# A change to a kernel

A Trainium2 kernel in raw Bass. Each change is traced through the code before it is run; then its result is given, and at the end why.

## The inputs

From the reference program:

~~~python
kernel_name = 'mk_adaln_attn_ffn_d2_seqx_r8_f1a274'
~~~

The reference program's inputs, by name, type and shape:

~~~text
x: float32 [4, 256, 256]
fside_BxSxS_0: float32 [4, 256, 256]
cond_512: float32 [4, 64]
L0_cond_w: float32 [256]
L0_cond_u: float32 [256]
L0_attn_Wq: float32 [256, 256]
L0_attn_Wk: float32 [256, 256]
L0_attn_Wv: float32 [256, 256]
L0_attn_Wo: float32 [256, 256]
L0_cond2_w: float32 [256]
L0_cond2_u: float32 [256]
L0_ffn_w1: float32 [1024, 256]
L0_ffn_g1: float32 [256]
L0_ffn_w2: float32 [1024, 256]
L0_ffn_g2: float32 [256]
L0_ffn_w3: float32 [256, 1024]
L0_ffn_g3: float32 [1024]
L1_cond_w: float32 [256]
L1_cond_u: float32 [256]
L1_attn_in_proj_w: float32 [1344, 256]
L1_attn_conv_w: float32 [768, 4]
L1_attn_conv_b: float32 [768]
L1_attn_dt_bias: float32 [64]
L1_attn_A_log: float32 [64]
L1_attn_D: float32 [64]
L1_attn_norm_w: float32 [512]
L1_attn_out_proj_w: float32 [256, 512]
L1_cond2_w: float32 [256]
L1_cond2_u: float32 [256]
L1_ffn_w_gate: float32 [8, 256]
L1_ffn_w1: float32 [8, 704, 256]
L1_ffn_w2: float32 [8, 256, 704]
L1_ffn_w3: float32 [8, 704, 256]
~~~

## The kernel

This version passes the check below. Parts that the changes do not touch are left out, as marked.

~~~python
import concourse.bass as bass
from concourse import mybir
from contextlib import ExitStack
from math import exp
P = 128
B, T, D = 4, 256, 256
N = B * T
CT = D // P
NT = N // P
HALF = 512
NCH = N // HALF
NH, HD = 16, 16
# ... lines 13 to 20 left out
HG = SH // 4
PROJ = DIN + DIN + 2 * NS + SH
NE, FF = 8, 704
BLK = N * 2 // P + NE - 1
# ... lines 25 to 35 stand in the diff
    FR = mybir.dt.float32r
    ALU = mybir.AluOpType
    ACT = mybir.ActivationFunctionType
    X = mybir.AxisListType.X
    with ExitStack() as ctx:
        def sb(name, shape, dt=F):
            return ctx.enter_context(nc.sbuf_tensor(name, shape, dt))
        def sem(name):
            return ctx.enter_context(nc.semaphore(name))
        ARENA = 30 * 1024
        arena_at = (nc.sbuf_base + 31) // 32 * 32
        arena = sb("arena", [P, ARENA])
# ... lines 48 to 53 left out
        R = sb("R", [P, 4, NCH, CT * HALF])
        ident = sb("ident", [P, P])
        identb = sb("identb", [P, P], BF)
        ones = sb("ones", [P, P])
        negmask = sb("negmask", [P, P], BF)
# ... lines 59 to 65 left out
        iota = sb("iota", [P, NE])
# ... lines 67 to 153 left out
        st = [arena[:, 29 * K + 512 * i:29 * K + 512 * (i + 1)] for i in range(2)]
        anegb = sb("anegb", [P, SH])
        anegj = sb("anegj", [P, HG])
        def placed(name, words, shape, dt):
# ... lines 158 to 184 stand in the diff
        top = sb("top", [P, NT, NE])
        tix = sb("tix", [P, NT, NE], U32)
# ... lines 187 to 205 stand in the diff
            return PS[:, i, 0:n]
# ... lines 207 to 227 stand in the diff
            def done(ins, name=own):
                count[name] = count.get(name, 0) + 1
                ins.then_inc(S[name], 1)
                eng.wait_ge(S[name], count[name])
# ... lines 232 to 234 left out
        def _(sp):
            def load(dst, src, group):
                sp.dma_start(dst, src).then_inc(ld[group], 16)
# ... lines 238 to 245 left out
            for n, m in (("ident", ident), ("negmask", negmaskf), ("ugt", ugt), ("tri", tri),
                         ("step", step), ("iota", iota)):
                load(m[:], a[n], "const")
            load(wqkvo, a["wqkvo"], "attn")
            load(hmask[:], a["hmask"], "attn")
# ... lines 251 to 288 stand in the diff
            def gate_add(i, k):
                c = i % 2
                g, nf, nb, df, db = sums[i == 1]
# ... lines 292 to 306 left out
            pool.wait_ge(ld["attn"], 32)
            pool.wait_ge(S["act_q"], 4)
            def masked(u):
                i, g = divmod(u, 4)
                if u >= QRING:
                    pool.wait_ge(S["pe_sc"], u - QRING + 1)
# ... lines 313 to 332 left out
            pool.wait_ge(S["dve_scale"], 1)
            pool.wait_ge(S["pool_z2"], 2)
            for c in range(2):
                pool.tensor_tensor(zs[c][1], zz[c][1], per_token(iscale[:, 1, :], c, D), ALU.mult).then_inc(S["pool_zs"], 1)
            for i in range(NT):
                pool.wait_ge(S["dve_h"], 2 * i + 2)
                pool.tensor_tensor(z3[:, i, :], hh[i % 2], gb[:, 2 * D:2 * D + H], ALU.mult).then_inc(S["pool_z3"], 1)
            def steps(i):
                if i >= 1:
                    pool.wait_ge(S["pe_seg"], 2 * i)
                pool.tensor_tensor(stp, dAj[:, i, :, :].unsqueeze(3).broadcast_to([P, NC, HG, Q]),
                                   step[:].unsqueeze(1).unsqueeze(1).broadcast_to([P, NC, HG, Q]),
                                   ALU.mult).then_inc(S["pool_stp"], 1)
                if i >= 1:
                    pool.wait_ge(S["pe_e"], i)
                pool.tensor_copy(dAe.rearrange("p (h j q) -> p h j q", h=HG, j=4),
                                 dA[:, i, :].rearrange("p (j h) -> p h j", j=4).unsqueeze(3).broadcast_to([P, HG, 4, SP_]))\
                    .then_inc(S["pool_dae"], 1)
            pool.wait_ge(S["dve_A"], 6)
            pool.memset(xbd[0].rearrange("p c h j q -> p (c h j q)"), 0.0).then_inc(S["pool_zero"], 1)
            pool.wait_ge(S["dve_dt"], 2)
            pool.wait_ge(S["dve_ddt"], 1)
            steps(0)
            pool.wait_ge(S["pe_dt"], 1)
            pool.wait_ge(S["pe_gate"], 8)
            pool.wait_ge(S["pe_xbc"], 6)
            pool.memset(xbd[1].rearrange("p c h j q -> p (c h j q)"), 0.0).then_inc(S["pool_zero"], 1)
            pool.memset(xbd[2].rearrange("p c h j q -> p (c h j q)"), 0.0).then_inc(S["pool_zero"], 1)
            steps(1)
            for i in range(NT):
                pool.wait_ge(S["act_seg"], 2 * i + 2)
                pool.wait_ge(S["dve_gm"], i + 1)
                pool.tensor_tensor(lm[i % MRING], lm[i % MRING], gm.unsqueeze(2).broadcast_to([P, NC, HG, Q]), ALU.mult)\
# ... lines 366 to 387 stand in the diff
            sc = nc.scalar
            LN_EXP = "natural_log_exp_and_others"
            sc.preload_act_table(ACT.Sigmoid)
            act.wait_ge(S["pe_cond"], 1)
            sc.activation(tf[:], bank(7, B), ACT.Sigmoid).then_inc(S["act_cond"], 1)
            sc.preload_act_table_set(LN_EXP)
            act.wait_ge(ld["small"], 64)
            done(sc.activation(ew[:], wu[:, :, 0, :], ACT.Exp))
            sc.activation(ew[:], ew[:], ACT.Exp, scale=-1.0).then_inc(S["act_exw"], 1)
            for ct in range(CT):
                act.wait_ge(S["dve_fmin"], ct + 1)
                sc.activation(ek[:, ct, :], ek[:, ct, :], ACT.Exp).then_inc(S["act_ek"], 1)
# ... lines 400 to 407 left out
            def reciprocal_guess(i):
# ... lines 409 to 411 left out
                sc.activation(db, db, ACT.Exp, scale=-1.0).then_inc(S["act_guess"], 1)
            bonus(0)
            bonus(1)
            act.wait_ge(ld["ffn"], 48)
# ... lines 416 to 419 left out
            def sigmoid_x(m, c):
                act.wait_ge(ld["x"], 16)
                if m:
                    act.wait_ge(S["dve_x"], [0, 4, X_ATT + 4, X_FFN + 2][m] + c * [0, 4, 4, 2][m])
                sc.activation(A[:, :, c * HALF:(c + 1) * HALF], xT[:, :, c * HALF:(c + 1) * HALF], ACT.Sigmoid)\
                    .then_inc(S["act_sg"], 1)
# ... lines 426 to 435 left out
            for i in range(4):
                act.wait_ge(S["pe_q"], i + 1)
                sc.activation(qT[:, i % 2, (i // 2) * HALF:(i // 2 + 1) * HALF], bank(i % 2), ACT.Copy,
                              scale=HD ** -0.5).then_inc(S["act_q"], 1)
# ... lines 440 to 542 left out
            def conv_start(k):
                act.wait_ge(S["pe_xbc"], k + 1)
                n = XBC_BANK[k]
                done(sc.activation(xc[:, k, :], PSB[:, n * HALF:(n + 2) * HALF], ACT.Identity,
                                   scale=convw[:, k, 3:4], bias=convb[:, k:k + 1]), "act_cv")
# ... lines 548 to 553 left out
            for k in range(6):
# ... lines 555 to 559 left out
                act.wait_ge(S["dve_cv"], k + 1)
                sc.activation(xc[:, k, :], xc[:, k, :], ACT.Silu).then_inc(S["act_xc"], 1)
            def squares(i):
                act.wait_ge(S["dve_hg"], i + 1)
                tok = slice(i * P, (i + 1) * P)
                sc.activation(xc[:, 0:XT, tok], ya[:, :, tok], ACT.Square).then_inc(S["act_hg2"], 1)
            for i in range(NT):
                if i >= MRING:
                    act.wait_ge(S["pe_yd"], i - MRING + 1)
                for h in range(2):
                    act.wait_ge(S["pe_seg"], 2 * i + h + 1)
                    sc.activation(lm[i % MRING].rearrange("p c h t -> p (c h t)")[:, h * K:(h + 1) * K], PSB[:, 0:2 * HALF],
                                  ACT.Exp).then_inc(S["act_seg"], 1)
                act.wait_ge(S["pe_e"], i + 1)
                if i >= 2:
                    act.wait_ge(S["dve_yo"], i - 1)
                sc.activation(es[i % 2], bank(2), ACT.Exp).then_inc(S["act_e"], 1)
                act.wait_ge(S["pe_tok"], i + 1)
                tok = slice(i * P, (i + 1) * P)
                for k in range(XT):
                    sc.activation(xc[:, k, tok], xc[:, k, tok], ACT.Copy, scale=dskip[:, k:k + 1]).then_inc(S["act_skip"], 1)
# ... lines 581 to 584 left out
            def root_of_half(c):
                act.wait_ge(S["dve_v2"], c + 1)
                sc.activation(rsb, rsb, ACT.Sqrt).then_inc(S["act_sq2"], 1)
# ... lines 588 to 633 stand in the diff
            v = nc.vector
            dve.wait_ge(ld["f"], 16)
            for ct in range(CT):
                done(v.tensor_scalar(ek[:, ct, :], fT[:, ct, :], 30.0, None, ALU.min), "dve_fmin")
# ... lines 638 to 644 left out
            dve.wait_ge(ld["small"], 64)
# ... lines 646 to 653 left out
            def gate_step(i, k):
# ... lines 655 to 658 left out
                if k == 0:
                    four = [P, CT, B // NCH, T]
# ... lines 661 to 682 left out
            def gate(m, c):
                dve.wait_ge(S["act_sg"], 2 * m + c + 1)
                a_ = A[:, :, c * HALF:(c + 1) * HALF]
                done(v.tensor_tensor(a_, a_, R[:, m, c, :].rearrange("p (a n) -> p a n", a=CT), ALU.mult), "dve_A")
# ... lines 687 to 694 left out
                done(v.tensor_tensor(wtmp[:], wtmp[:], wsc[:], ALU.mult), "dve_ln")
            def keys_values(c):
                for mt in range(CT):
                    dve.wait_ge(S["pe_k"], CT * c + mt + 1)
                    done(v.tensor_copy(kT[:, mt, c * HALF:(c + 1) * HALF], bank(2 + mt)), "dve_k")
                for i in range(4 * c, 4 * c + 4):
                    dve.wait_ge(S["pe_v"], i + 1)
                    done(v.tensor_copy(vv[:, i, :, 0:HD], bank(4 + i % 4, D).rearrange("p (h d) -> p h d", h=NH)), "dve_v")
# ... lines 703 to 720 left out
            def ternary(w):
                dve.wait_ge(S["act_tanh"], w + 1)
                done(v.tensor_scalar(wter[:, w, :], R[:, 1 + w].rearrange("p c n -> p (c n)"), MAGIC, MAGIC,
                                     ALU.add, ALU.subtract), "dve_tern")
            done(v.memset(vv[:, :, :, HD:VW], 1.0))
# ... lines 726 to 733 stand in the diff
                sl = xT[:, :, i * P:(i + 1) * P]
                done(v.tensor_tensor(sl, sl, PS[:, 7, 256:512].rearrange("p (a n) -> p a n", a=CT), ALU.add), "dve_x")
            def normalise(i):
                dve.wait_ge(S["pe_z"], 4 * (i + 1))
                zp = PS[:, 6, 0:NH * VW].rearrange("p (h d) -> p h d", h=NH)
                done(v.reciprocal(rinv[:, i % 2, :], zp[:, :, HD]))
                if i >= 2:
                    dve.wait_ge(S["pe_zt"], i - 1)
                done(v.tensor_tensor(zn[i % 2].rearrange("p (h d) -> p h d", h=NH), zp[:, :, 0:HD],
                                     rinv[:, i % 2, :].unsqueeze(2).broadcast_to([P, NH, HD]), ALU.mult), "dve_zn")
            for u in range(32):
# ... lines 745 to 747 left out
                dve.wait_ge(S["pe_sc"], u + 1)
                if u >= 2:
                    dve.wait_ge(S["act_exp"], 4 * (u - 1))
                src = PSB[:, 2 * (u % 2) * HALF:(2 * (u % 2) + 2) * HALF].rearrange("p (j s) -> p j s", j=4)
                done(v.tensor_reduce(nmx[:, u % 2, :], src[:, :, 0:P * (tt + 1)], X, ALU.max, negate=True), "dve_max")
# ... lines 753 to 780 left out
            done(v.tensor_scalar(msq[:], ss[:], 1.0 / D, 1e-8, ALU.mult, ALU.add), "dve_var")
# ... lines 782 to 791 left out
            done(v.scalar_tensor_tensor(iscale[:], ipeak[:], 127.0, r1, ALU.mult, ALU.mult), "dve_scale")
# ... lines 793 to 803 left out
                done(v.tensor_tensor(sl, sl, PS[:, 5, 0:256].rearrange("p (a n) -> p a n", a=2), ALU.add), "dve_x")
# ... lines 805 to 820 left out
                    done(v.tensor_scalar(msq3[:, t], ss3[:, t], 1.0 / H, 1e-8, ALU.mult, ALU.add), "dve_var3")
# ... lines 822 to 827 left out
                    done(v.scalar_tensor_tensor(iscale3[:, t], iscale3[:, t], 127.0, rms3[:, t], ALU.mult, ALU.mult), "dve_scale3")
# ... lines 829 to 848 left out
            done(v.tensor_tensor(dA, dt, anegb[:].unsqueeze(1).broadcast_to([P, NT, SH]), ALU.mult), "dve_dt")
# ... lines 850 to 859 left out
                    done(v.tensor_tensor(ddt, dt, t1.rearrange("p (i h) -> p i h", i=NT), ALU.mult), "dve_ddt")
# ... lines 861 to 877 left out
                    done(v.tensor_tensor(hjp(xdd[i % 2]), hjp(xt), nat(ddt[:, i, :]), ALU.mult), "dve_tok")
# ... lines 879 to 898 left out
                done(v.tensor_tensor(st[n], st[n], bank(7), ALU.add), "dve_s")
            def mean_of_half(c):
                dve.wait_ge(S["pe_var"], c + 1)
                done(v.tensor_scalar(rsb, bank(c), 1.0 / DIN, 1e-5, ALU.mult, ALU.add), "dve_v2")
# ... lines 903 to 905 left out
            def gated(i):
                yt = ya[:, :, i * P:(i + 1) * P]
                dve.wait_ge(S["pe_yd"], i + 1)
                done(v.tensor_tensor(yt, yo[i % 2].rearrange("p (a n) -> p a n", a=XT),
                                     bank(6).rearrange("p (a n) -> p a n", a=XT), ALU.add), "dve_y")
                dve.wait_ge(S["act_skip"], 4 * (i + 1))
                done(v.tensor_tensor(yt, yt, xc[:, 0:XT, i * P:(i + 1) * P], ALU.add))
                done(v.tensor_tensor(yt, yt, sg[:, :, i * P:(i + 1) * P], ALU.mult), "dve_hg")
# ... lines 914 to 916 left out
            for i in range(NT):
                for c in range(NC):
                    state(i, c)
                    if i % 2 and c == NC - 1 and i + 1 < NT:
                        dve.wait_ge(S["pe_yo"], 4 * i + 3)
# ... lines 922 to 926 left out
                dve.wait_ge(S["pe_yo"], 4 * (i + 1))
                dve.wait_ge(S["act_e"], i + 1)
                done(v.tensor_tensor(yo[i % 2], es[i % 2], bank(3), ALU.mult), "dve_yo")
# ... lines 930 to 933 left out
            def finish(ch):
                for mt in range(CT):
                    k = 2 * ch + mt
                    dve.wait_ge(S["pe_op"], k + 1)
# ... lines 938 to 1016 stand in the diff
            def acc(dst, pairs, name=None):
                for n, (l, r) in enumerate(pairs):
                    last = mm(dst, l, r, start=(n == 0), stop=(n == len(pairs) - 1))
                if name:
                    last.then_inc(S[name], 1)
                return last
            pe.wait_ge(ld["small"], 64)
# ... lines 1024 to 1026 left out
            pe.wait_ge(ld["attn"], 32)
            pe.wait_ge(ld["const"], 6 * 16)
            for ch in range(NCH):
                pe.wait_ge(S["dve_A"], ch + 1)
                for mt in range(CT):
                    for qk in range(2):
                        if ch:
                            pe.wait_ge(S["act_q" if qk == 0 else "dve_k"], mt + 1)
# ... lines 1035 to 1038 left out
                for i in range(4 * ch, 4 * ch + 4):
                    if ch:
                        pe.wait_ge(S["dve_v"], i - 3)
                    acc(bank(4 + i % 4, D), [(A[:, kt, i * P:(i + 1) * P], wqkvo[:, 2, kt, :]) for kt in range(CT)], "pe_v")
            def scores(u):
# ... lines 1044 to 1046 left out
                if u >= 2:
                    pe.wait_ge(S["act_exp"], 4 * (u - 1))
# ... lines 1049 to 1270 left out
            for i in range(NT):
                for c in range(NC):
# ... lines 1273 to 1276 left out
                    pe.wait_ge(S["dve_tok"], i + 1)
                    pe.wait_ge(S["dve_s"], 8 * (i // 2) + 4 * (i % 2) + c + 1)
                    if i and c == 0:
                        pe.wait_ge(S["dve_yo"], i)
# ... lines 1281 to 1286 left out
                    last.then_inc(S["pe_yo"], 1)
# ... lines 1288 to 1300 left out
            def logits(c):
                pe.wait_ge(S["dve_A"], 7 + c)
                for i in range(4 * c, 4 * c + 4):
                    acc(PS[:, c, (i % 4) * NE:(i % 4 + 1) * NE], [(A[:, kt, i * P:(i + 1) * P], wgate[:, kt, :]) for kt in range(CT)], "pe_lg")
            def token_rows(c):
                for i in range(4):
# ... lines 1307 to 1342 stand in the diff
                    pe.wait_ge(S["act_xbt"], b)
                else:
                    pe.wait_ge(S["act_xtok"], 1)
                for k in range(CT):
                    last = nc.tensor.transpose(PS[:, 6, k * P:(k + 1) * P], xin[:, b % RING, k * P:(k + 1) * P], ident[:])
                last.then_inc(S["pe_xbt"], 1)
            def up_block(b):
                w, u = ring[:, b % RING, :], 3 * (b % 2)
                pe.wait_ge(ld_ring[b % RING], 16 * (b // RING + 1))
                pe.wait_ge(S["act_xbt"], b + 1)
                if b >= 2:
                    pe.wait_ge(S["dve_hb"], b - 1)
                def tile(dst, t):
# ... lines 1356 to 1371 stand in the diff
                    pe.wait_ge(S["act_xtok"], 1)
                h = hb[b % 2]
                last = acc(bank(7, D), [(h[:, f * P:(f + 1) * P], w[:, f, :]) for f in range(5)]
                           + [(h[0:64, 640:768], w[0:64, 5, :])])
                last.then_inc(S["pe_y"], 1)
            turn_block(0)
            pe.wait_ge(S["act_xtok"], 2)
# ... lines 1379 to 1392 left out
def arrange(x):
    import numpy as np
    f4 = np.float32
# ... lines 1396 to 1399 left out
    def rows(v):
        return np.ascontiguousarray(np.broadcast_to(v, (P,) + v.shape))
# ... lines 1402 to 1425 left out
    def up(w):
        return w.transpose(0, 2, 1).reshape(NE, CT, P, FF)
    w1, w3 = up(x["L1_ffn_w1"]), up(x["L1_ffn_w3"])
    full = FF // P * P
    both = np.concatenate([w1[..., :full], w3[..., :full], w1[..., full:], w3[..., full:]], 3)
    dn = np.zeros((NE, FT * P, D), f4)
# ... lines 1432 to 1444 stand in the diff
    o["negmask"] = np.where(r[None, :] > r[:, None], -3.3e38, 0.0).astype(f4)
    same = (r[:, None] // Q) == (r[None, :] // Q)
    o["ugt"] = (same & (r[:, None] > r[None, :])).astype(f4)
    o["tri"] = (same & (r[:, None] <= r[None, :])).astype(f4)
    o["cones"] = np.ascontiguousarray(np.broadcast_to(((r[:, None] // Q) == np.arange(NC)[None, :])[:, :, None], (P, NC, P))).astype(f4)
    o["step"] = ((r[:, None] % Q) <= np.arange(Q)[None, :]).astype(f4)
    o["notfirst"] = rows((np.arange(T) > 0).astype(f4))
    o["hmask"] = ((r[:, None] // HD) == np.arange(8)[None, :]).astype(f4)
    o["iota"] = rows(np.arange(NE, dtype=f4))
    return {k: np.ascontiguousarray(v) for k, v in o.items()}
# ... lines 1455 to 1463 stand in the diff
    from concourse.bass_utils import run_bass_kernel_spmd
    arrays = arrange({k: np.asarray(v) for k, v in inputs.items()})
    nc = bacc.Bacc("TRN2", target_bir_lowering=False, num_devices=1)
# ... lines 1467 to 1470 stand in the diff
~~~

## The check

Each version is built for the chip and then run in the instruction-level simulator with its race detector on. The run must end, and the outputs must be finite and agree with the reference within bounds. A version can fail by a data race, a semaphore race, a deadlock, NaN or inf, wrong values, a read of memory that it has not written, or a refusal by the build. The simulator fills memory that was never written with NaN and refuses most reads of bytes that still belong to an earlier tile.

## Change 1, to the kernel above

~~~diff
--- before.py
+++ after.py
@@ -25,11 +25,12 @@
 FT = 6
 UPW = 11 * P
 EW = CT * UPW + FT * D
-ROW = D + 4
 RING = 4
+YB = 4
+OUT = 2 * N
 E30 = exp(30.0)
 MAGIC = 1.5 * 2.0 ** 23
-def build(nc, a, slots, out):
+def build(nc, a, arow, ypair, out):
     F = mybir.dt.float32
     BF = mybir.dt.bfloat16
     U32 = mybir.dt.uint32
@@ -158,27 +159,31 @@
             return nc.alloc_sbuf_tensor_at(name, shape, dt, offset=arena_at + 4 * words)
         ring = arena[:, 0:RING * EW].rearrange("p (r n) -> p r n", r=RING)
         o = RING * EW
-        rows = arena[:, o:o + NT * ROW].rearrange("p (i n) -> p i n", i=NT)
-        o += NT * ROW
+        rows = arena[:, o:o + NT * D].rearrange("p (i n) -> p i n", i=NT)
+        o += NT * D
         xtok = arena[:, o:o + NT * D].rearrange("p (i n) -> p i n", i=NT)
         o += NT * D
         assert o <= 24 * K + 512
         o = 25 * K
-        xin = arena[:, o:o + RING * ROW].rearrange("p (r n) -> p r n", r=RING)
-        o += RING * ROW
+        xin = arena[:, o:o + RING * D].rearrange("p (r n) -> p r n", r=RING)
+        o += RING * D
         xbT = [arena[:, o + 256 * i:o + 256 * (i + 1)].rearrange("p (k n) -> p k n", k=CT) for i in range(2)]
         o += 512
         sl = [arena[:, o + 768 * i:o + 768 * (i + 1)] for i in range(2)]
         o += 2 * 768
-        yb = [arena[:, o + 256 * i:o + 256 * (i + 1)] for i in range(2)]
-        o += 512
+        yb = [arena[:, o + 256 * i:o + 256 * (i + 1)] for i in range(YB)]
+        o += 256 * YB
         assert o <= 30 * K
         hb = [R[:, 0].rearrange("p c n -> p (c n)")[:, 768 * i:768 * (i + 1)] for i in range(2)]
-        dummy = sb("spare_row", [P, ROW])
-        ids = sb("ids", [P, NT], U32)
-        e1024 = sb("e1024", [P, NE])
-        c64 = sb("c64", [P, NE])
+        spent_gate = R[:, 1].rearrange("p c n -> p (c n)")
+        posoh = spent_gate[:, 0:1024].bitcast(BF).rearrange("p (s i n) -> p s i n", s=2, i=NT)
+        tokv = spent_gate[:, 1024:1024 + 2 * NT * BLK].bitcast(BF).rearrange("p (s i v b) -> p s i v b", s=2, i=NT, v=2)
+        y01 = [arena[:, NT * D * s:NT * D * (s + 1)].rearrange("p (i n) -> p i n", i=NT) for s in range(2)]
         biota = sb("biota", [P, BLK])
+        iop = sb("iop", [P, P])
+        pcol = sb("pcol", [P, 1])
+        padrow = sb("padrow", [P, BLK])
+        tcol = sb("tcol", [P, 2, NT])
         ub = sb("ub", [P, P], BF)
         oneb = sb("oneb", [P, P], BF)
         lg = sb("lg", [P, NT, NE])
@@ -187,19 +192,24 @@
         tixf = sb("tixf", [P, NT, NE])
         oh = sb("oh", [P, 2, NT, NE])
         mb = sb("mb", [P, NT, NE], BF)
-        rank = sb("rank", [P, 4, NE])
-        pick = sb("pick", [P, 2, 4, NE])
-        slotf = sb("slotf", [P, 2, NT])
-        slot = sb("slot", [P, 2, NT], U32)
+        pick = sb("pick", [P, 2, NT, NE])
+        rnk = sb("rnk", [P, 2, NT])
+        pos = sb("pos", [P, 2, NT])
+        quo = sb("quo", [P, 2, NT])
+        blk = sb("blk", [P, 2, NT])
+        delta = sb("delta", [P, NT])
+        wt = sb("wt", [P, 2, NT])
+        here = sb("here", [P, 2, NT, BLK])
         nblk = sb("nblk", [P, NE])
         bend = sb("bend", [P, NE])
         bst = sb("bst", [P, NE])
         ble = sb("ble", [P, BLK, NE])
-        bin_ = sb("bin", [P, BLK, NE])
-        bval = sb("bval", [P, BLK, NE])
-        tabf = sb("tabf", [P, 2, BLK])
-        tab = sb("tab", [P, 2, BLK], U32)
-        wcol = sb("wcol", [P, 2, 1])
+        tabf = sb("tabf", [P, BLK])
+        tab = sb("tab", [P, BLK], U32)
+        idf = sb("idf", [P, BLK])
+        spare = sb("spare", [P, BLK])
+        oid = sb("oid", [P, BLK], U32)
+        gid = sb("gid", [P, BLK], U32)
         PS = ctx.enter_context(nc.psum_tensor("PS", [P, 8, HALF], F))
         PSB = PS[:, :, :].rearrange("p b n -> p (b n)")
         def bank(i, n=HALF):
@@ -207,21 +217,21 @@
         ld = {k: sem("ld_" + k) for k in ("x", "f", "const", "small", "ffn", "attn", "ssd", "gb", "cones", "route")}
         ld_ring = [sem(f"ld_ring{i}") for i in range(RING)]
         ld_xin = [sem(f"ld_xin{i}") for i in range(RING)]
-        st_init = sem("st_init")
+        ld_dn = [sem(f"ld_dn{i}") for i in range(RING)]
+        ld_y = [sem(f"ld_y{i}") for i in range(2)]
         st_row = sem("st_row")
-        st_x = sem("st_x")
         st_y = sem("st_y")
+        st_out = sem("st_out")
         NAMES = """pool_qm dve_self act_self pool_self pe_cond act_cond dve_fmin act_euk dve_fc dve_den act_guess dve_R
             dve_scan pool_den pool_num dve_g dve_nf act_wabs act_ek pe_wsum dve_winv act_tanh dve_tern act_exw
-            act_atanh dve_ln act_sg dve_A pe_q pe_k pe_v act_q dve_k dve_v pe_sc dve_max act_exp pe_pt act_pt
-            pe_z dve_zn pe_zt act_zt pe_wo dve_x pe_at act_atok pool_z2 act_ss dve_var act_sqrt dve_scale
-            pool_zs dve_xq pe_xqt act_xqt pe_h act_sw dve_h act_ss3 pool_z3 dve_var3 act_sqrt3 dve_scale3 act_y3
-            dve_hq pe_hqt act_hqt pe_o act_o pe_ot pe_gate act_gate pe_xbc act_cv dve_cv act_xc pe_dt dve_dtx
-            act_sp2 dve_dt pe_dec act_dec act_cd dve_ddt pool_zero pe_tok dve_xbd dve_tok pool_stp pool_dae
-            pe_seg act_seg dve_gm pool_m pe_e act_e pe_yd pe_yo dve_yo dve_y pe_sl dve_s act_skip dve_hg act_hg2
-            act_opw pe_var dve_v2 act_sq2 pe_op pe_lg dve_mask dve_delta act_w1 dve_row pe_rank dve_slot dve_tab
-            pe_atok act_rows pe_xtok act_xtok pe_xbt act_xbt pe_up1 pe_up2 pe_up3 act_si dve_hb dve_w pe_y act_y
-            dve_const""".split()
+            act_atanh dve_ln act_sg dve_A pe_q pe_k pe_v act_q dve_k dve_v pe_sc dve_max act_exp pe_pt act_pt pe_z
+            dve_zn pe_zt act_zt pe_wo dve_x pe_at act_atok pool_z2 act_ss dve_var act_sqrt dve_scale pool_zs dve_xq
+            pe_xqt act_xqt pe_h act_sw dve_h act_ss3 pool_z3 dve_var3 act_sqrt3 dve_scale3 act_y3 dve_hq pe_hqt
+            act_hqt pe_o act_o pe_ot pe_gate act_gate pe_xbc act_cv dve_cv act_xc pe_dt dve_dtx act_sp2 dve_dt pe_dec
+            act_dec act_cd dve_ddt pool_zero pe_tok dve_xbd dve_tok pool_stp pool_dae pe_seg act_seg dve_gm pool_m
+            pe_e act_e pe_yd pe_yo dve_yo dve_y pe_sl dve_s act_skip dve_hg act_hg2 act_opw pe_var dve_v2 act_sq2
+            pe_op pe_lg dve_mask pe_rank dve_tab pe_xtok act_xtok pe_xbt act_xbt act_si dve_hb pe_y act_y dve_tokv
+            pe_ids dve_gid dve_out pe_up""".split()
         S = {n: sem(n) for n in NAMES}
         def chained(eng, own):
             count = {}
@@ -251,38 +261,38 @@
             for n, m in (("inproj", inproj), ("outproj", outproj), ("convw", convw), ("convb", convb), ("dtb", dtb),
                          ("alog", alog), ("alogj", alogj), ("dskip", dskip), ("normw", normw), ("wgate", wgate)):
                 load(m[:], a[n], "ssd")
-            for n, m in (("dummy", dummy), ("ids", ids), ("e1024", e1024), ("c64", c64), ("biota", biota)):
+            for n, m in (("biota", biota), ("iop", iop), ("pcol", pcol), ("padrow", padrow), ("tcol", tcol)):
                 load(m[:], a[n], "route")
-            sp.wait_ge(ld["route"], 5 * 16)
-            sp.dma_start(slots.rearrange("k p n -> p k n"), dummy[:].unsqueeze(1).broadcast_to([P, 8 * NE + 1, ROW]))\
-                .then_inc(st_init, 16)
-            sp.dma_start(out[N:N + P, :], dummy[:, 0:D]).then_inc(st_init, 16)
             sp.wait_ge(S["dve_R"], 8)
             sp.wait_ge(S["act_euk"], 16)
             load(gb, a["gb"], "gb")
             sp.wait_ge(S["pe_sc"], 32)
             load(cones[:], a["cones"], "cones")
             for c in range(2):
-                sp.wait_ge(S["act_xtok"], c + 1)
-                sp.dma_start(out[512 * c:512 * (c + 1), :].rearrange("(i p) n -> p i n", p=P), xtok[:, 4 * c:4 * c + 4, :])\
-                    .then_inc(st_x, 16)
+                sp.wait_ge(S["act_atok"], c + 3)
+                sp.dma_start(arow[512 * c:512 * (c + 1), :].rearrange("(i p) n -> p i n", p=P), rows[:, 4 * c:4 * c + 4, :])\
+                    .then_inc(st_row, 16)
+            sp.wait_ge(S["pe_op"], 4)
             sp.wait_ge(S["dve_tab"], 1)
-            sp.wait_ge(S["pe_op"], 4)
             for b in range(BLK):
                 r = b % RING
                 if b >= RING:
                     sp.wait_ge(S["pe_y"], b - RING + 1)
-                e = sp.value_load(tab[0:1, 0, b:b + 1], min_val=0, max_val=NE - 1)
-                sp.dma_start(ring[:, r, :], a["moe"][bass.ds(e, 1), :, :].rearrange("e p n -> (e p) n")).then_inc(ld_ring[r], 16)
-                if b == 0:
-                    sp.wait_ge(st_row, 16 * 2 * NT)
-                if b >= RING:
-                    sp.wait_ge(S["act_y"], b - RING + 1)
-                    sp.wait_ge(st_y, 16 * (b - RING + 1))
-                k = sp.value_load(tab[0:1, 1, b:b + 1], min_val=0, max_val=8 * NE)
-                sp.dma_start(xin[:, r, :], slots[bass.ds(k, 1), :, :].rearrange("e p n -> (e p) n")).then_inc(ld_xin[r], 16)
-            sp.wait_ge(st_x, 32)
+                e = sp.value_load(tab[0:1, b:b + 1], min_val=0, max_val=NE - 1)
+                we = a["moe"][bass.ds(e, 1), :, :].rearrange("e p n -> (e p) n")
+                sp.dma_start(ring[:, r, 0:CT * UPW], we[:, 0:CT * UPW]).then_inc(ld_ring[r], 16)
+                sp.dma_start(ring[:, r, CT * UPW:EW], we[:, CT * UPW:EW]).then_inc(ld_dn[r], 16)
             sp.wait_ge(st_y, 16 * BLK)
+            for c in range(2):
+                h = slice(4 * c, 4 * c + 4)
+                for s in range(2):
+                    sp.dma_start(y01[s][:, h, :], ypair[N * s + 512 * c:N * s + 512 * (c + 1), :]
+                                 .rearrange("(i p) n -> p i n", p=P)).then_inc(ld_y[c], 16)
+            for i in range(0, NT, 2):
+                sp.wait_ge(S["dve_out"], i + 2)
+                sp.dma_start(out[P * i:P * (i + 2), :].rearrange("(i p) n -> p i n", p=P), xtok[:, i:i + 2, :])\
+                    .then_inc(st_out, 16)
+            sp.wait_ge(st_out, 16 * NT // 2)
         @block.gpsimd
         def _(pool):
             done = chained(pool, "pool_self")
@@ -366,22 +376,21 @@
                     .then_inc(S["pool_m"], 1)
                 if i + 2 < NT:
                     steps(i + 2)
-            pool.wait_ge(st_init, 32)
-            for i in range(NT):
-                pool.wait_ge(S["dve_slot"], i // 4 + 1)
-                pool.wait_ge(S["act_rows"], i // 4 + 1)
-                pool.wait_ge(S["dve_row"], i // 4 + 1)
-                for c in range(2):
-                    pool.indirect_dma_start(slots.rearrange("k p n -> (k p) n"),
-                                            bass.IndirectOffsetOnAxis(ap=slot[:, c, i:i + 1], axis=0),
-                                            rows[:, i, :], None).then_inc(st_row, 16)
-            pool.wait_ge(st_x, 32)
+            def gather(b):
+                if b >= RING:
+                    pool.wait_ge(S["pe_xbt"], b - RING + 1)
+                pool.indirect_dma_start(xin[:, b % RING, :], None, arow,
+                                        bass.IndirectOffsetOnAxis(ap=gid[:, b:b + 1], axis=0)).then_inc(ld_xin[b % RING], 16)
+            pool.wait_ge(st_row, 32)
+            pool.wait_ge(S["dve_gid"], 1)
+            for b in range(RING):
+                gather(b)
             for b in range(BLK):
                 pool.wait_ge(S["act_y"], b + 1)
-                if b:
-                    pool.wait_ge(st_y, 16 * b)
-                pool.indirect_dma_start(out, bass.IndirectOffsetOnAxis(ap=xin[:, b % RING, D:D + 1].bitcast(U32), axis=0),
-                                        yb[b % 2], None, compute_op=ALU.add).then_inc(st_y, 16)
+                pool.indirect_dma_start(ypair, bass.IndirectOffsetOnAxis(ap=oid[:, b:b + 1], axis=0),
+                                        yb[b % YB], None).then_inc(st_y, 16)
+                if b + RING < BLK:
+                    gather(b + RING)
         @block.scalar
         def _(act):
             done = chained(act, "act_self")
@@ -588,46 +597,49 @@
             root_of_half(0)
             squares(NT - 1)
             root_of_half(1)
-            for c in range(2):
-                sigmoid_x(3, c)
-                act.wait_ge(S["pe_atok"], c + 1)
-                sc.activation(rows[:, 4 * c:4 * c + 4, 0:D], PSB[:, (6 - 2 * c) * HALF:(8 - 2 * c) * HALF].rearrange("p (i n) -> p i n", i=4),
-                              ACT.Copy).then_inc(S["act_rows"], 1)
-            for c in range(2):
-                act.wait_ge(S["dve_delta"], c + 1)
-                sc.activation(rows[:, 4 * c:4 * c + 4, D + 2], slotf[:, 0, 4 * c:4 * c + 4], ACT.Sigmoid)\
-                    .then_inc(S["act_w1"], 1)
-            for c in range(2):
+            def token_rows(c):
+                act.wait_ge(S["pe_at"], c + 3)
+                sc.activation(rows[:, 4 * c:4 * c + 4, :], PSB[:, (6 - 2 * c) * HALF:(8 - 2 * c) * HALF].rearrange("p (i n) -> p i n", i=4),
+                              ACT.Copy).then_inc(S["act_atok"], 1)
+            def token_x(c):
                 act.wait_ge(S["pe_xtok"], c + 1)
-                sc.activation(xtok[:, 4 * c:4 * c + 4, :], PSB[:, (6 - 4 * c) * HALF:(8 - 4 * c) * HALF].rearrange("p (i n) -> p i n", i=4),
+                sc.activation(xtok[:, 4 * c:4 * c + 4, :], PSB[:, (6 - 2 * c) * HALF:(8 - 2 * c) * HALF].rearrange("p (i n) -> p i n", i=4),
                               ACT.Copy).then_inc(S["act_xtok"], 1)
+            sigmoid_x(3, 0)
+            sigmoid_x(3, 1)
+            token_rows(0)
+            token_rows(1)
+            token_x(0)
+            token_x(1)
+            act.wait_ge(S["dve_mask"], 2)
+            sc.activation(wt[:, 0, :], delta[:], ACT.Sigmoid)
+            sc.activation(wt[:, 1, :], delta[:], ACT.Sigmoid, scale=-1.0).then_inc(S["act_xtok"], 1)
             sc.preload_act_table(ACT.Silu)
             def turned_block(b):
                 act.wait_ge(S["pe_xbt"], b + 1)
                 if b >= 2:
-                    act.wait_ge(S["pe_up3"], b - 1)
+                    act.wait_ge(S["pe_up"], 3 * (b - 1))
                 sc.activation(xbT[b % 2].rearrange("p k n -> p (k n)"), bank(6, 256), ACT.Copy).then_inc(S["act_xbt"], 1)
             def silu_block(b):
                 if b >= 2:
                     act.wait_ge(S["dve_hb"], b - 1)
-                act.wait_ge(S["pe_up1"], b + 1)
+                act.wait_ge(S["pe_up"], 3 * b + 1)
                 sc.activation(sl[b % 2][:, 0:512], bank(3 * (b % 2)), ACT.Silu).then_inc(S["act_si"], 1)
-                act.wait_ge(S["pe_up2"], b + 1)
+                act.wait_ge(S["pe_up"], 3 * b + 2)
                 sc.activation(sl[b % 2][:, 512:768], bank(3 * (b % 2) + 1, 256), ACT.Silu).then_inc(S["act_si"], 1)
-            def weighted(b):
+            def result(b):
                 act.wait_ge(S["pe_y"], b + 1)
-                act.wait_ge(S["dve_w"], b + 1)
-                if b >= 2:
-                    act.wait_ge(st_y, 16 * (b - 1))
-                sc.activation(yb[b % 2], bank(7, 256), ACT.Copy, scale=wcol[:, b % 2, :]).then_inc(S["act_y"], 1)
+                if b >= YB:
+                    act.wait_ge(st_y, 16 * (b - YB + 1))
+                sc.activation(yb[b % YB], bank(7, 256), ACT.Copy).then_inc(S["act_y"], 1)
             turned_block(0)
             for b in range(BLK):
                 silu_block(b)
                 if b + 1 < BLK:
                     turned_block(b + 1)
                 if b:
-                    weighted(b - 1)
-            weighted(BLK - 1)
+                    result(b - 1)
+            result(BLK - 1)
         @block.vector
         def _(dve):
             done = chained(dve, "dve_self")
@@ -726,8 +738,8 @@
             dve.wait_ge(ld["const"], 6 * 16)
             done(v.tensor_copy(identb[:], ident[:]))
             done(v.tensor_copy(negmask[:], negmaskf))
-            done(v.tensor_scalar(ub[:], negmask[:], 0.0, None, ALU.is_lt), "dve_const")
-            done(v.tensor_copy(oneb[:], ones[:]), "dve_const")
+            done(v.tensor_scalar(ub[:], negmask[:], 0.0, None, ALU.is_lt))
+            done(v.tensor_copy(oneb[:], ones[:]))
             keys_values(1)
             def add_attention(i):
                 dve.wait_ge(S["pe_wo"], i + 1)
@@ -938,79 +950,96 @@
                     done(v.tensor_tensor(t1, bank((2, 4, 5, 3)[k]), rsb, ALU.mult))
                     add_x(t1, mt, ch, "dve_x")
             b48 = [P, 4, NE]
-            def top_two(c):
+            def top_values(c):
                 h = slice(4 * c, 4 * c + 4)
                 dve.wait_ge(S["pe_lg"], 4 * (c + 1))
                 done(v.tensor_copy(lg[:, h, :], bank(c, 4 * NE).rearrange("p (i e) -> p i e", i=4)))
                 for i in range(4 * c, 4 * c + 4):
                     done(v.max(top[:, i, :], lg[:, i, :]))
+            def top_two(c):
+                h = slice(4 * c, 4 * c + 4)
+                for i in range(4 * c, 4 * c + 4):
                     done(v.max_index(tix[:, i, :], top[:, i, :], lg[:, i, :]))
                 done(v.tensor_copy(tixf[:, h, 0:2], tix[:, h, 0:2]))
                 for s in range(2):
                     done(v.tensor_tensor(oh[:, s, h, :], iota[:].unsqueeze(1).broadcast_to(b48),
                                          tixf[:, h, s:s + 1].broadcast_to(b48), ALU.is_equal))
+                done(v.tensor_tensor(delta[:, h], top[:, h, 0], top[:, h, 1], ALU.subtract))
                 done(v.tensor_tensor(mb[:, h, :], oh[:, 0, h, :], oh[:, 1, h, :], ALU.add), "dve_mask")
-                done(v.tensor_tensor(slotf[:, 0, h], top[:, h, 1], top[:, h, 0], ALU.subtract), "dve_delta")
-                done(v.tensor_copy(rows[:, h, D].bitcast(U32), ids[:, h]))
-                done(v.tensor_copy(rows[:, h, D + 1], tixf[:, h, 0]))
             def places(c):
                 h = slice(4 * c, 4 * c + 4)
-                dve.wait_ge(S["pe_rank"], c + 1)
-                done(v.tensor_tensor(rank[:], bank(c, 4 * NE).rearrange("p (i e) -> p i e", i=4),
-                                     e1024[:].unsqueeze(1).broadcast_to(b48), ALU.add))
+                dve.wait_ge(S["pe_rank"], 2 * c + 1)
                 for s in range(2):
-                    done(v.tensor_tensor(pick[:, s], rank[:], oh[:, s, h, :], ALU.mult))
-                dve.wait_ge(S["act_w1"], c + 1)
-                done(v.tensor_reduce(slotf[:, :, h], pick[:], X, ALU.add))
-                done(v.tensor_copy(slot[:, :, h], slotf[:, :, h]), "dve_slot")
-                done(v.tensor_scalar(rows[:, h, D + 3], rows[:, h, D + 2], -2.0, 1.0, ALU.mult, ALU.add), "dve_row")
+                    done(v.tensor_tensor(pick[:, s, h, :], bank(c, 4 * NE).rearrange("p (i e) -> p i e", i=4), oh[:, s, h, :], ALU.mult))
+                done(v.tensor_reduce(rnk[:, :, h], pick[:, :, h, :], X, ALU.add))
+                done(v.tensor_scalar(quo[:, :, h], rnk[:, :, h], 1.0 / P, -63.5 / P, ALU.mult, ALU.add))
+                done(v.tensor_scalar(quo[:, :, h], quo[:, :, h], MAGIC, MAGIC, ALU.add, ALU.subtract))
+                done(v.scalar_tensor_tensor(pos[:, :, h], quo[:, :, h], -float(P), rnk[:, :, h], ALU.mult, ALU.add))
+                four = [P, 4, P]
+                for s in range(2):
+                    done(v.tensor_tensor(posoh[:, s, h, :], iop[:].unsqueeze(1).broadcast_to(four),
+                                         pos[:, s, h].unsqueeze(2).broadcast_to(four), ALU.is_equal))
             def blocks():
                 bb = [P, BLK, NE]
-                done(v.tensor_scalar(nblk[:], PS[:, 1, 4 * NE:5 * NE], 1.0 / P, 63.5 / P, ALU.mult, ALU.add))
+                dve.wait_ge(S["pe_rank"], 2)
+                done(v.tensor_scalar(nblk[:], bank(2, NE), 1.0 / P, 63.5 / P, ALU.mult, ALU.add))
                 done(v.tensor_scalar(nblk[:], nblk[:], MAGIC, MAGIC, ALU.add, ALU.subtract))
                 done(v.tensor_tensor_scan(bend[:], ones[:, 0:NE], nblk[:], 0.0, ALU.mult, ALU.add))
+                done(v.tensor_tensor(ble[:], bend[:].unsqueeze(1).broadcast_to(bb), biota[:].unsqueeze(2).broadcast_to(bb), ALU.is_le))
+                done(v.tensor_reduce(tabf[:], ble[:], X, ALU.add))
+                done(v.tensor_scalar(tab[:], tabf[:], NE - 1.0, None, ALU.min), "dve_tab")
                 done(v.tensor_tensor(bst[:], bend[:], nblk[:], ALU.subtract))
-                n = biota[:].unsqueeze(2).broadcast_to(bb)
-                done(v.tensor_tensor(ble[:], bend[:].unsqueeze(1).broadcast_to(bb), n, ALU.is_le))
-                done(v.tensor_tensor(bin_[:], bst[:].unsqueeze(1).broadcast_to(bb), n, ALU.is_le))
-                done(v.tensor_tensor(bin_[:], bin_[:], ble[:], ALU.subtract))
-                done(v.tensor_tensor(bval[:], bin_[:], iota[:].unsqueeze(1).broadcast_to(bb), ALU.mult))
-                done(v.tensor_reduce(tabf[:, 0, :], bval[:], X, ALU.add))
-                done(v.tensor_tensor(bst[:], c64[:], bst[:], ALU.subtract))
-                done(v.tensor_tensor(bval[:], bst[:].unsqueeze(1).broadcast_to(bb), n, ALU.add))
-                done(v.tensor_tensor(bval[:], bval[:], bin_[:], ALU.mult))
-                done(v.tensor_reduce(tabf[:, 1, :], bval[:], X, ALU.add))
-                done(v.tensor_copy(tab[:, 0, :], tabf[:, 0, :]))
-                done(v.tensor_scalar(tab[:, 1, :], tabf[:, 1, :], 8.0 * NE, None, ALU.add), "dve_tab")
+            def tokens_of_blocks():
+                each = [P, 2 * NT, NE]
+                done(v.tensor_tensor(pick[:].rearrange("p s i e -> p (s i) e"), oh[:].rearrange("p s i e -> p (s i) e"),
+                                     bst[:].unsqueeze(1).broadcast_to(each), ALU.mult))
+                done(v.tensor_reduce(blk[:], pick[:], X, ALU.add))
+                done(v.tensor_tensor(blk[:], blk[:], quo[:], ALU.add))
+                each = [P, 2 * NT, BLK]
+                done(v.tensor_tensor(here[:].rearrange("p s i b -> p (s i) b"), biota[:].unsqueeze(1).broadcast_to(each),
+                                     blk[:].rearrange("p s i -> p (s i)").unsqueeze(2).broadcast_to(each), ALU.is_equal))
+                done(v.tensor_tensor(tokv[:].rearrange("p s i v b -> p (s i) v b")[:, :, 0, :], here[:].rearrange("p s i b -> p (s i) b"),
+                                     tcol[:].rearrange("p s i -> p (s i)").unsqueeze(2).broadcast_to(each), ALU.mult))
+                done(v.tensor_scalar(tokv[:].rearrange("p s i v b -> p (s i) v b")[:, :, 1, :], here[:].rearrange("p s i b -> p (s i) b"),
+                                     pcol[:], None, ALU.mult), "dve_tokv")
+                dve.wait_ge(S["pe_ids"], 1)
+                done(v.tensor_copy(spare[:], PS[:, 0, 64 + BLK:64 + 2 * BLK]))
+                done(v.scalar_tensor_tensor(idf[:], PS[:, 0, 64:64 + BLK], float(P), spare[:], ALU.mult, ALU.add))
+                done(v.scalar_tensor_tensor(spare[:], idf[:], 0.0, padrow[:], ALU.is_equal, ALU.mult))
+                done(v.scalar_tensor_tensor(oid[:], idf[:], float(OUT), spare[:], ALU.add, ALU.add))
+                done(v.tensor_scalar(gid[:], oid[:], N - 1, None, ALU.bitwise_and), "dve_gid")
             finish(0)
             mean_of_half(1)
             root_to_inverse(1)
             gate(3, 0)
             finish(1)
+            top_values(0)
+            gate(3, 1)
             top_two(0)
-            gate(3, 1)
+            top_values(1)
+            top_two(1)
             places(0)
-            top_two(1)
+            blocks()
             places(1)
-            blocks()
+            tokens_of_blocks()
             def hidden_block(b):
                 h, u = hb[b % 2], 3 * (b % 2)
-                dve.wait_ge(ld_xin[b % RING], 16 * (b // RING + 1))
-                if b >= 2:
-                    dve.wait_ge(S["act_y"], b - 1)
-                xr = xin[:, b % RING, :]
-                done(v.tensor_scalar(wcol[:, b % 2, :], xr[:, D + 1:D + 2], tabf[:, 0, b:b + 1], xr[:, D + 3:D + 4],
-                                     ALU.is_equal, ALU.mult))
-                done(v.tensor_tensor(wcol[:, b % 2, :], wcol[:, b % 2, :], xr[:, D + 2:D + 3], ALU.add), "dve_w")
                 if b >= 2:
                     dve.wait_ge(S["pe_y"], b - 1)
                 dve.wait_ge(S["act_si"], 2 * b + 2)
                 done(v.tensor_tensor(h[:, 512:640], sl[b % 2][:, 512:640], PS[:, u + 1, 256:384], ALU.mult))
                 done(v.tensor_tensor(h[0:64, 640:768], PS[64:128, u + 1, 128:256], sl[b % 2][0:64, 640:768], ALU.mult))
-                dve.wait_ge(S["pe_up3"], b + 1)
+                dve.wait_ge(S["pe_up"], 3 * b + 3)
                 done(v.tensor_tensor(h[:, 0:512], sl[b % 2][:, 0:512], bank(u + 2), ALU.mult), "dve_hb")
             for b in range(BLK):
                 hidden_block(b)
+            dve.wait_ge(S["act_xtok"], 3)
+            for i in range(NT):
+                if i % 4 == 0:
+                    dve.wait_ge(ld_y[i // 4], 32)
+                for s in range(2):
+                    done(v.scalar_tensor_tensor(xtok[:, i, :], y01[s][:, i, :], wt[:, s, i:i + 1], xtok[:, i, :],
+                                                ALU.mult, ALU.add), "dve_out" if s else "dve_self")
         @block.tensor
         def _(pe):
             mm = nc.tensor.matmul
@@ -1307,36 +1336,39 @@
                     for ct in range(CT):
                         n = (6 - 2 * c) * HALF + i * D + ct * P
                         last = nc.tensor.transpose(PSB[:, n:n + P], A[:, ct, (4 * c + i) * P:(4 * c + i + 1) * P], ident[:])
-                last.then_inc(S["pe_atok"], 1)
+                last.then_inc(S["pe_at"], 1)
             def ranks(c):
                 pe.wait_ge(S["dve_mask"], c + 1)
-                if c == 0:
-                    pe.wait_ge(S["dve_const"], 2)
+                if c:
+                    acc(bank(2, NE), [(oneb[:], mb[:, k, :]) for k in range(NT)], "pe_rank")
                 o = bank(c, 4 * NE).rearrange("p (i e) -> p i e", i=4)
-                m = mb[:, 4 * c:4 * c + 4, :]
                 for i in range(4):
                     for k in range(4 * c + i + 1):
                         last = mm(o[:, i, :], ub[:] if k == 4 * c + i else oneb[:], mb[:, k, :], start=(k == 0), stop=(k == 4 * c + i))
-                if c:
-                    last = acc(PS[:, 1, 4 * NE:5 * NE], [(oneb[:], mb[:, k, :]) for k in range(NT)])
                 last.then_inc(S["pe_rank"], 1)
+            def block_tokens():
+                pe.wait_ge(S["dve_tokv"], 1)
+                acc(PS[:, 0, 64:64 + 2 * BLK], [(posoh[:, s, i, :], tokv[:, s, i, :, :].rearrange("p v b -> p (v b)"))
+                                                for s in range(2) for i in range(NT)], "pe_ids")
             def token_x(c):
                 for i in range(4):
                     for ct in range(CT):
-                        n = (6 - 4 * c) * HALF + i * D + ct * P
+                        n = (6 - 2 * c) * HALF + i * D + ct * P
                         last = nc.tensor.transpose(PSB[:, n:n + P], xT[:, ct, (4 * c + i) * P:(4 * c + i + 1) * P], ident[:])
                 last.then_inc(S["pe_xtok"], 1)
             logits(0)
             pe.wait_ge(S["dve_y"], NT)
             token_rows(0)
+            logits(1)
             ranks(0)
-            logits(1)
             pe.wait_ge(S["dve_x"], X_SSD)
             token_rows(1)
             ranks(1)
-            pe.wait_ge(S["act_rows"], 1)
+            pe.wait_ge(S["act_atok"], 3)
             token_x(0)
+            pe.wait_ge(S["act_atok"], 4)
             token_x(1)
+            block_tokens()
             def turn_block(b):
                 pe.wait_ge(ld_xin[b % RING], 16 * (b // RING + 1))
                 if b:
@@ -1356,16 +1388,17 @@
                     return acc(dst, [(w[:, k * UPW + t * P:k * UPW + (t + 1) * P], xbT[b % 2][:, k, :]) for k in range(CT)])
                 for t in range(4):
                     last = tile(PS[:, u, t * P:(t + 1) * P], t)
-                last.then_inc(S["pe_up1"], 1)
+                last.then_inc(S["pe_up"], 1)
                 for n, t in enumerate((4, 10, 9)):
                     last = tile(PS[:, u + 1, n * P:(n + 1) * P], t)
-                last.then_inc(S["pe_up2"], 1)
+                last.then_inc(S["pe_up"], 1)
                 for t in range(4):
                     last = tile(PS[:, u + 2, t * P:(t + 1) * P], 5 + t)
-                last.then_inc(S["pe_up3"], 1)
+                last.then_inc(S["pe_up"], 1)
             def down_block(b):
                 w = ring[:, b % RING, CT * UPW:].rearrange("p (f n) -> p f n", f=FT)
                 pe.wait_ge(S["dve_hb"], b + 1)
+                pe.wait_ge(ld_dn[b % RING], 16 * (b // RING + 1))
                 if b:
                     pe.wait_ge(S["act_y"], b)
                 else:
@@ -1432,13 +1465,11 @@
     dn[:, :FF] = x["L1_ffn_w2"].transpose(0, 2, 1)
     o["moe"] = np.concatenate([both.transpose(0, 2, 1, 3).reshape(NE, P, CT * UPW),
                                dn.reshape(NE, FT, P, D).transpose(0, 2, 1, 3).reshape(NE, P, FT * D)], 2)
-    spare = np.zeros((P, ROW), f4)
-    spare.view(np.uint32)[:, D] = N + np.arange(P)
-    o["dummy"] = spare
-    o["ids"] = np.ascontiguousarray(np.arange(N, dtype=np.uint32).reshape(NT, P).T)
-    o["e1024"] = rows(1024 * np.arange(NE, dtype=f4))
-    o["c64"] = rows((8 * np.arange(NE) - 8 * NE).astype(f4))
     o["biota"] = rows(np.arange(BLK, dtype=f4))
+    o["iop"] = rows(np.arange(P, dtype=f4))
+    o["pcol"] = np.arange(P, dtype=f4).reshape(P, 1)
+    o["padrow"] = np.ascontiguousarray(np.arange(BLK * P, dtype=f4).reshape(BLK, P).T)
+    o["tcol"] = rows((np.arange(2 * NT) - 2 * NT).astype(f4).reshape(2, NT))
     r = np.arange(P)
     o["ident"] = np.eye(P, dtype=f4)
     o["ones"] = np.ones((P, P), f4)
@@ -1455,9 +1486,10 @@
 def program(nc, arrays):
     args = {n: nc.dram_tensor("in_" + n, v.shape, mybir.dt.from_np(v.dtype), kind="ExternalInput").ap()
             for n, v in arrays.items()}
-    out = nc.dram_tensor("out_0", (N + P, D), mybir.dt.float32, kind="ExternalOutput").ap()
-    slots = nc.dram_tensor("slots", (8 * NE + 1, P, ROW), mybir.dt.float32, kind="Internal").ap()
-    build(nc, args, slots, out)
+    out = nc.dram_tensor("out_0", (N, D), mybir.dt.float32, kind="ExternalOutput").ap()
+    arow = nc.dram_tensor("arow", (N, D), mybir.dt.float32, kind="Internal").ap()
+    ypair = nc.dram_tensor("ypair", (OUT + BLK * P, D), mybir.dt.float32, kind="Internal").ap()
+    build(nc, args, arow, ypair, out)
 def kernel(**inputs):
     import numpy as np
     import concourse.bacc as bacc
@@ -1467,4 +1499,4 @@
     program(nc, arrays)
     r = run_bass_kernel_spmd(nc, [{"in_" + n: v for n, v in arrays.items()}], core_ids=[0])
     got = r.results[0]["out_0"]
-    return np.ascontiguousarray(got[:N]).reshape(B, T, D)
+    return np.ascontiguousarray(got).reshape(B, T, D)
~~~

### Trace

1. Hunks in order.
 - Constants and `build`: ROW and slots give way to arow, ypair, `YB = 4` and `OUT = 2048`.
 - Arena and SBUF: rows, xin and yb are resized; posoh and tokv lie in R[:,1]; y01 lies over the ring; new small tensors are added.
 - Semaphores: ld_dn, ld_y, st_out, pe_up, dve_tokv, pe_ids, dve_gid and dve_out arrive; st_init, st_x, dve_const and others leave.
 - SP: loses its route wait, stores rows to arow, splits the ring loads, and at the end reloads ypair and stores out.
 - Pool: gathers xin by gid and scatters yb by oid, without waiting on earlier scatters.
 - ACT: token_rows, token_x, wt, pe_up counts, and `result` with four yb buffers.
 - DVE: two self-counted constants, reordered routing, tokens_of_blocks, final weighted sum.
 - PE: ranks counts, block_tokens in bank 0, token_x banks, ld_dn wait.
 - Host: new tables; out becomes (N, D).

2. Arena sums. EW = 2·1408 + 1536 = 4352, so the ring takes 17408 words. rows is 17408–19456 and xtok 19456–21504. With K = 1024, xin is 25600–26624, xbT reaches 27136, sl 28672 and yb 29696, which is exactly where `st` starts. Separate SBUF tensors remove 874 words and add 890, which is negligible. posoh uses 2·8·128 bf16 = 1024 words. tokv uses 2·8·2·23 = 736 bf16 = 368 words. Both fit the 2048 words of R[:,1].

3. Are the new indices right? tcol holds −16…−1 and pcol 0…127, all exact in bf16. A real slot gets 128·tcol + p in −2048…−1, so adding 2048 gives s·1024 + i·128 + p. An empty slot gets idf = 0 and oid = 2048 + 128b + p, at most 2048 + 2943, inside ypair. `gid` keeps the low ten bits, so it always names a row of arow. quo at rank 127 is 63.5/128, rounding to 0; at 128 it is 64.5/128, rounding to 1. The block counts round likewise. Each token has two slots, so rows 0–2047 of ypair are all written before the reload.

4. PSUM around routing. pe_rank becomes 1 after ranks(0), 2 after the bank 2 totals, 3 after ranks(1). `places` waits for 1 and 3, `blocks` for 2. Bank 2 was last read by `finish`; PE has passed `pe.wait_ge(S["dve_x"], X_SSD)` by then. block_tokens writes bank 0 after dve_tokv, which follows the DVE reads of that bank. up_block(0) rewrites bank 0 only after an xin gather, itself after dve_gid. token_x(0) uses banks 6 and 7 after act_atok 3, token_x(1) banks 4 and 5 after act_atok 4. The earlier counts of pe_at and act_atok are in left-out lines.

5. Did removing dve_const expose ub or oneb? PE still waits for dve_mask, which DVE issues long after the self-waited copies. That covers them.

6. SP's wait on ld["route"] is removed. DVE reads biota, iop, pcol, padrow and tcol. No printed DVE line waits for that group, but the group still has five loads, so an unseen DVE wait would need no edit. This cannot be decided from the print.

7. Deadlock among the routing engines? ACT does both sigmoid halves first; the second needs finish(1), which needs no token_rows copy on ACT. DVE does top_values(0) after PE's logits(0), then gate(3,1); PE's logits(1) needs that gate. ranks(0) follows logits(1) and needs top_two(0). No cycle.

8. Block loop. gather(0..3) are issued first. gather(4) follows scatter 0 and waits for pe_xbt 1. ACT in trip b needs turned_block(b+1), whose gather follows scatter b−3, which needs result(b−3), finished two trips earlier. The last trip issues no further gather, since 22 + 4 ≥ 23. ld_ring, ld_dn and ld_xin each have one semaphore per slot, and a slot is reloaded only after its consumer.

9. The scatter semaphore. Pool does `pool.wait_ge(S["act_y"], b + 1)`, then the indirect DMA from `yb[b % YB]` with `.then_inc(st_y, 16)`. The removed lines were `if b: pool.wait_ge(st_y, 16 * b)`, which kept a single scatter in flight. ACT now reuses a buffer under `act.wait_ge(st_y, 16 * (b - YB + 1))`.

10. How many scatters can be in flight? result(0)…result(3) wait for no st_y, so more than one scatter can be outstanding on one semaphore. Pool's only intervening waits are act_y and, in `gather`, pe_xbt. result(4) then waits for st_y ≥ 16 before overwriting yb[0], which scatter 0 reads. At b = 10 the wait is 112, meant for scatters 0–6, while scatter 9 may be in flight. At b = 22 it is 304, while 19–21 may be in flight.

11. Does one queue order the completions? The Trainium skill's DMA page says that each of the 16 engines adds its own +1 and that engines finish independently. It says that when two DMAs in flight share a semaphore, later early completions can fill the count, and asks for one semaphore per in-flight slot. While scatters 0 and 1 are both outstanding, some engines may have posted for both while another has not finished scatter 0, and the count is already 16.

12. Other shared semaphores. st_row is waited only at 32, its total. st_out is waited only at 64, the total of four stores. ld_y[c] is waited at 32, its total. SP's final st_y wait is 368 = 16·23, also the total. Those are sound; only ACT's partial st_y waits are left in question.

13. Tail. y01 overwrites the ring after st_y 368, which implies every pe_y. DVE waits for act_xtok 3 and ld_y; the weights are sigmoid(±(top0 − top1)). out is stored two tiles at a time after dve_out i + 2. Nothing fails here.

14. Weighing. Routing arithmetic, banks and slots hold as printed. The route wait stays open on unseen lines. The one concrete risk is that removing Pool's per-scatter wait leaves several scatters on st_y while ACT waits for partial counts from block 4 on. The forecast is a semaphore race reported there. The doubt is whether the checker regards scatters of one Pool queue as finishing in order.

Verdict before the run: it fails with a semaphore race (chance of passing: 30 in 100).

### Result

The version passed the check.

## Why change 1 passed

A near version failed with a data race:

~~~text
PsumBankConflict: PSUM bank conflict (core 0): DVE READ(PS) and the earlier PE WRITE(PS) both use PSUM bank 1, partitions 0-31, and nothing orders them: the earlier instruction is PE instruction #2039 and engine DVE is only synchronized with PE instructions through #2013.
Prior Instruction I-6359 :  PE Matmult out=[dt.float32@PS_set+536:[[4096, 128], [1, 8]]] in=[dt.bfloat16@mb_set+56:[[64, 128], [1, 8]], dt.bfloat16@ub_set:[[128, 128], [1, 128]]] start_tensor_calc=False stop_tensor_calc=True tile_size=(128, 128) tile_position=(0, 0)  update:S[pe_rank]++1
[cut]
~~~

From that version to this one (the hunks that bear on the fault; 5 others are left out):

~~~diff
--- before.py
+++ after.py
@@ -603,5 +604,5 @@
             def token_x(c):
                 act.wait_ge(S["pe_xtok"], c + 1)
-                sc.activation(xtok[:, 4 * c:4 * c + 4, :], PSB[:, (6 - 4 * c) * HALF:(8 - 4 * c) * HALF].rearrange("p (i n) -> p i n", i=4),
+                sc.activation(xtok[:, 4 * c:4 * c + 4, :], PSB[:, (6 - 2 * c) * HALF:(8 - 2 * c) * HALF].rearrange("p (i n) -> p i n", i=4),
                               ACT.Copy).then_inc(S["act_xtok"], 1)
             sigmoid_x(3, 0)
@@ -982,5 +983,5 @@
                 bb = [P, BLK, NE]
                 dve.wait_ge(S["pe_rank"], 2)
-                done(v.tensor_scalar(nblk[:], PS[:, 1, 4 * NE:5 * NE], 1.0 / P, 63.5 / P, ALU.mult, ALU.add))
+                done(v.tensor_scalar(nblk[:], bank(2, NE), 1.0 / P, 63.5 / P, ALU.mult, ALU.add))
                 done(v.tensor_scalar(nblk[:], nblk[:], MAGIC, MAGIC, ALU.add, ALU.subtract))
                 done(v.tensor_tensor_scan(bend[:], ones[:, 0:NE], nblk[:], 0.0, ALU.mult, ALU.add))
@@ -1340,5 +1341,5 @@
                 pe.wait_ge(S["dve_mask"], c + 1)
                 if c:
-                    acc(PS[:, 1, 4 * NE:5 * NE], [(oneb[:], mb[:, k, :]) for k in range(NT)], "pe_rank")
+                    acc(bank(2, NE), [(oneb[:], mb[:, k, :]) for k in range(NT)], "pe_rank")
                 o = bank(c, 4 * NE).rearrange("p (i e) -> p i e", i=4)
                 for i in range(4):
@@ -1353,5 +1354,5 @@
                 for i in range(4):
                     for ct in range(CT):
-                        n = (6 - 4 * c) * HALF + i * D + ct * P
+                        n = (6 - 2 * c) * HALF + i * D + ct * P
                         last = nc.tensor.transpose(PSB[:, n:n + P], xT[:, ct, (4 * c + i) * P:(4 * c + i + 1) * P], ident[:])
                 last.then_inc(S["pe_xtok"], 1)
@@ -1366,4 +1367,5 @@
             pe.wait_ge(S["act_atok"], 3)
             token_x(0)
+            pe.wait_ge(S["act_atok"], 4)
             token_x(1)
             block_tokens()
~~~

The place most easily broken is the early `blocks()` read. `ranks(1)` issues the totals first, bumping `pe_rank` to 2, then goes straight on to 5 + 6 + 7 + 8 = 26 rank matmuls into bank 1. DVE waits only `dve.wait_ge(S["pe_rank"], 2)`, so nothing orders its read against those writes.

The near version kept the totals in `PS[:, 1, 4 * NE:5 * NE]`, the same bank as the ranks. Its message fits: DVE was synchronized through PE #2013, and #2039 is 26 later, the last rank matmul (`PS_set+536` = 512 + 24, `mb_set+56`). The message is cut before the DVE read, but `nblk` is the only printed DVE read of that bank between the waits for 2 and 3. Disjoint columns do not help: the Trainium skill's PSUM page says collisions go by bank and quadrant.

Here `acc(bank(2, NE), ...)` and `bank(2, NE)` move the totals away, and `places(1)`, which does read bank 1, waits for 3. The move needed two more edits: `token_x(1)` would have overwritten banks 2 and 3, so it now uses `(6 - 2 * c) * HALF`, banks 4 and 5. The added `pe.wait_ge(S["act_atok"], 4)` orders that after ACT's copy out of those banks. Earlier use of bank 2 is closed by `pe.wait_ge(S["dve_x"], X_SSD)`.

The trace in hindsight. Step 14 went wrong as a forecast. It took step 11, which states the skill page's rule for the chip, to mean that the race detector would reject `act.wait_ge(st_y, 16 * (b - YB + 1))` because several scatters share `st_y`. The wait values in step 10 are right, but the passing run shows the check accepts these waits. Every `st_y` increment comes from a scatter that Pool issues in program order, and before `result(b)` ACT has waited in `turned_block`, through `pe_xbt` and PE's `ld_xin` wait, for a gather that Pool issued after the scatters counted; likely the checker takes that gather's completion to cover them, though no message states its rule. Step 14 named a doubt about the order of one Pool queue and still ranked the race first.

The passing version still has the sharing. The skill's DMA page asks for one semaphore per in-flight slot, and the pass does not settle the chip; not run there.

Step 4 listed the waits 1, 2 and 3 and closed bank 2's history, but never noted that PE is writing bank 1 while `blocks()` reads, which is why `bank(2, NE)` matters. Step 6's route question produced no error in the run.

To carry over. When a semaphore increment is moved ahead of the rest of a matmul sequence so that a reader can start early, check that the reader's PSUM bank differs from every bank the remaining matmuls write, and that the new bank's other users are ordered too. Do not take the checker's acceptance of this shared DMA semaphore as a licence for partial counts: under the skill page's per-engine completion rule, check that something the waiter has already waited for covers the DMAs counted, or that no later DMA on the semaphore is issued until the counted ones have been waited for.
